# Re-ordered software pipeline of the first cross-attention phase: query/key projection issued earlier on TensorE and ScalarE, layer-norm application moved two tiles ahead on VectorE

A Trainium2 kernel in raw Bass, reviewed for correctness before it was run.

## The reference

~~~python
import numpy as np
import jax
import jax.numpy as jnp
def _softmax(x, axis=-1):
    return jax.nn.softmax(x, axis=axis)
def _gelu(x):
    return jax.nn.gelu(x, approximate=True)
def _silu(x):
    return jax.nn.silu(x)
def _sigmoid(x):
    return jax.nn.sigmoid(x)
def _layernorm(x, axis=-1, eps=1e-05):
    m = jnp.mean(x, axis=axis, keepdims=True)
    v = jnp.var(x, axis=axis, keepdims=True)
    return (x - m) / jnp.sqrt(v + eps)
def _scatter_add(tgt, idx, src, axis=0):
    return tgt.at[idx].add(src)
def _segment_sum(src, seg, n):
    return jax.ops.segment_sum(src, seg, n)
kernel_name = 'mk_flamingo_gated_d2_seqx_r8_2f57c0'
def setup_inputs(seed: int=0):
    np.random.seed(seed)
    _w = jnp.asarray
    def _rec_inputs():
        import jax
        import jax.numpy as jnp
        _rk = jax.random.key(seed)
        x = -0.0003929 + 0.9999 * jax.random.normal(jax.random.fold_in(_rk, 1), (32, 64, 256), jnp.float32)
        _lenS = 64 - jax.random.randint(jax.random.fold_in(_rk, 7), (32,), 0, max(1, 64 // 4) + 1, jnp.int32)
        _lenS2 = 64 - jax.random.randint(jax.random.fold_in(_rk, 8), (32,), 0, max(1, 64 // 4) + 1, jnp.int32)
        _ctx_2048P = jax.random.normal(jax.random.fold_in(_rk, 11), (32, 16, 256), jnp.float32)
        _ctx_2048c = jax.random.dirichlet(jax.random.fold_in(_rk, 511), 0.3 * jnp.ones((16,), jnp.float32), (32, 64))
        _ctx_2048t = jnp.einsum('bsk,bkd->bsd', _ctx_2048c, _ctx_2048P)
        _ctx_2048t = _ctx_2048t * jax.lax.rsqrt(jnp.mean(jnp.square(_ctx_2048t)) + 1e-12) * 0.953939
        ctx_2048 = 2.81802e-05 + 1.00001 * (_ctx_2048t + 0.3 * jax.random.normal(jax.random.fold_in(_rk, 611), (32, 64, 256), jnp.float32))
        _g = jax.random.normal(jax.random.fold_in(_rk, 9001), (2, 2), jnp.float32)
        _g = jnp.sign(_g) * jnp.maximum(jnp.abs(_g), 1.0) + (_g == 0) * 1.0
        g_xattn = _g[0]
        g_ffn = _g[1]
        return (x, ctx_2048, g_xattn, g_ffn)
    x, ctx_2048, g_xattn, g_ffn = _rec_inputs()
    def _L0_xattn_setup():
        import jax, jax.numpy as jnp
        import numpy as np
        NUM_HEADS = 8
        def _proj(W, x):
            return jnp.einsum('oi,bin->bon', W, x)
        def _split_heads(x, h):
            B, D, N = x.shape
            return x.reshape(B, D, h, N // h).transpose(2, 0, 1, 3)
        def _mha(XQ, XK, XV, Wq, Wk, Wv, Wo):
            B, D, N = XQ.shape
            h = NUM_HEADS
            Nh = N // h
            q = _split_heads(_proj(Wq, XQ), h)
            k = _split_heads(_proj(Wk, XK), h)
            v = _split_heads(_proj(Wv, XV), h)
            scores = jnp.einsum('hbdn,hben->hbde', q, k) / jnp.sqrt(jnp.asarray(Nh, q.dtype))
            p = jax.nn.softmax(scores, axis=-1)
            out = jnp.einsum('hbde,hben->hbdn', p, v)
            attn_heads = out.transpose(1, 2, 0, 3).reshape(B, D, N)
            return _proj(Wo, XQ - attn_heads)
        key = jax.random.key(seed)
        ks = jax.random.split(key, 7)
        B, D, N = (16, 64, 256)
        sc = 1.0 / np.sqrt(D)
        return {'X_Query': jax.random.normal(ks[0], (B, D, N), jnp.float32), 'X_Key': jax.random.normal(ks[1], (B, D, N), jnp.float32), 'X_Value': jax.random.normal(ks[2], (B, D, N), jnp.float32), 'W_q': jax.random.normal(ks[3], (D, D), jnp.float32) * sc, 'W_k': jax.random.normal(ks[4], (D, D), jnp.float32) * sc, 'W_v': jax.random.normal(ks[5], (D, D), jnp.float32) * sc, 'W_o': jax.random.normal(ks[6], (D, D), jnp.float32) * sc}
    _L0_xattn_all = _L0_xattn_setup()
    _L0_xattn_in = {k: v for k, v in _L0_xattn_all.items() if k in ('W_q', 'W_k', 'W_v', 'W_o')}
    del _L0_xattn_all
    def _L0_ffn_setup():
        import jax, jax.numpy as jnp
        import numpy as np
        def _sparsify_2to4(h):
            B, S, I = h.shape
            g = h.reshape(B, S, I // 4, 4)
            a = jnp.abs(g)
            _, idx = jax.lax.top_k(a, 2)
            pos = jnp.arange(4)
            mask = (pos == idx[..., 0:1]) | (pos == idx[..., 1:2])
            return (g * mask.astype(g.dtype)).reshape(B, S, I)
        key = jax.random.key(seed)
        k1, k2, k3, k4 = jax.random.split(key, 4)
        B, S, H, I = (4, 256, 256, 1024)
        x = jax.random.normal(k1, (B, S, H), dtype=jnp.float32)
        w_gate = jax.random.normal(k2, (H, I), dtype=jnp.float32) / np.sqrt(H)
        w_up = jax.random.normal(k3, (H, I), dtype=jnp.float32) / np.sqrt(H)
        w_down = jax.random.normal(k4, (I, H), dtype=jnp.float32) / np.sqrt(I)
        return {'x': x, 'w_gate': w_gate, 'w_up': w_up, 'w_down': w_down}
    _L0_ffn_all = _L0_ffn_setup()
    _L0_ffn_in = {k: v for k, v in _L0_ffn_all.items() if k in ('w_gate', 'w_up', 'w_down')}
    del _L0_ffn_all
    def _L1_xattn_setup():
        import jax, jax.numpy as jnp
        import numpy as np
        N_HEAD = 8
        key = jax.random.key(seed)
        k1, k2, k3 = jax.random.split(key, 3)
        B, D, L = (4, 128, 256)
        q = jax.random.normal(k1, (B, D, L), dtype=jnp.float32)
        k = jax.random.normal(k2, (B, D, L), dtype=jnp.float32)
        v = jax.random.normal(k3, (B, D, L), dtype=jnp.float32)
        gamma = jnp.ones((), dtype=jnp.float32)
        return {'q': q, 'k': k, 'v': v, 'gamma': gamma}
    _L1_xattn_all = _L1_xattn_setup()
    _L1_xattn_in = {k: v for k, v in _L1_xattn_all.items() if k in ('gamma',)}
    del _L1_xattn_all
    def _L1_ffn_setup():
        import jax, jax.numpy as jnp
        import numpy as np
        E = 8
        TOP_K = 2
        D = 256
        DE = 176
        DS = 352
        B, S = (2, 256)
        key = jax.random.key(seed)
        ks = jax.random.split(key, 8)
        std = 0.02
        return {'x': jax.random.normal(ks[0], (B, S, D), jnp.float32), 'W_router': jax.random.normal(ks[1], (D, E), jnp.float32) * std, 'We_gate': jax.random.normal(ks[2], (E, D, DE), jnp.float32) * std, 'We_up': jax.random.normal(ks[3], (E, D, DE), jnp.float32) * std, 'We_down': jax.random.normal(ks[4], (E, DE, D), jnp.float32) * std, 'Ws_gate': jax.random.normal(ks[5], (D, DS), jnp.float32) * std, 'Ws_up': jax.random.normal(ks[6], (D, DS), jnp.float32) * std, 'Ws_down': jax.random.normal(ks[7], (DS, D), jnp.float32) * std}
    _L1_ffn_all = _L1_ffn_setup()
    _L1_ffn_in = {k: v for k, v in _L1_ffn_all.items() if k in ('W_router', 'We_gate', 'We_up', 'We_down', 'Ws_gate', 'Ws_up', 'Ws_down')}
    del _L1_ffn_all
    return {'x': x, 'ctx_2048': ctx_2048, 'g_xattn': g_xattn, 'g_ffn': g_ffn, 'L0_xattn_W_q': _L0_xattn_in['W_q'], 'L0_xattn_W_k': _L0_xattn_in['W_k'], 'L0_xattn_W_v': _L0_xattn_in['W_v'], 'L0_xattn_W_o': _L0_xattn_in['W_o'], 'L0_ffn_w_gate': _L0_ffn_in['w_gate'], 'L0_ffn_w_up': _L0_ffn_in['w_up'], 'L0_ffn_w_down': _L0_ffn_in['w_down'], 'L1_xattn_gamma': _L1_xattn_in['gamma'], 'L1_ffn_W_router': _L1_ffn_in['W_router'], 'L1_ffn_We_gate': _L1_ffn_in['We_gate'], 'L1_ffn_We_up': _L1_ffn_in['We_up'], 'L1_ffn_We_down': _L1_ffn_in['We_down'], 'L1_ffn_Ws_gate': _L1_ffn_in['Ws_gate'], 'L1_ffn_Ws_up': _L1_ffn_in['Ws_up'], 'L1_ffn_Ws_down': _L1_ffn_in['Ws_down']}
def reference(x, ctx_2048, g_xattn, g_ffn, L0_xattn_W_q, L0_xattn_W_k, L0_xattn_W_v, L0_xattn_W_o, L0_ffn_w_gate, L0_ffn_w_up, L0_ffn_w_down, L1_xattn_gamma, L1_ffn_W_router, L1_ffn_We_gate, L1_ffn_We_up, L1_ffn_We_down, L1_ffn_Ws_gate, L1_ffn_Ws_up, L1_ffn_Ws_down):
    import jax
    import jax.numpy as jnp
    def _L0_xattn_ref(X_Query, X_Key, X_Value, W_q, W_k, W_v, W_o):
        import jax, jax.numpy as jnp
        import numpy as np
        NUM_HEADS = 8
        def _proj(W, x):
            return jnp.einsum('oi,bin->bon', W, x)
        def _split_heads(x, h):
            B, D, N = x.shape
            return x.reshape(B, D, h, N // h).transpose(2, 0, 1, 3)
        def _mha(XQ, XK, XV, Wq, Wk, Wv, Wo):
            B, D, N = XQ.shape
            h = NUM_HEADS
            Nh = N // h
            q = _split_heads(_proj(Wq, XQ), h)
            k = _split_heads(_proj(Wk, XK), h)
            v = _split_heads(_proj(Wv, XV), h)
            scores = jnp.einsum('hbdn,hben->hbde', q, k) / jnp.sqrt(jnp.asarray(Nh, q.dtype))
            p = jax.nn.softmax(scores, axis=-1)
            out = jnp.einsum('hbde,hben->hbdn', p, v)
            attn_heads = out.transpose(1, 2, 0, 3).reshape(B, D, N)
            return _proj(Wo, XQ - attn_heads)
        return _mha(X_Query, X_Key, X_Value, W_q, W_k, W_v, W_o)
    def _L0_ffn_ref(x, w_gate, w_up, w_down):
        import jax, jax.numpy as jnp
        import numpy as np
        def _sparsify_2to4(h):
            B, S, I = h.shape
            g = h.reshape(B, S, I // 4, 4)
            a = jnp.abs(g)
            _, idx = jax.lax.top_k(a, 2)
            pos = jnp.arange(4)
            mask = (pos == idx[..., 0:1]) | (pos == idx[..., 1:2])
            return (g * mask.astype(g.dtype)).reshape(B, S, I)
        h = jax.nn.silu(jnp.einsum('bsh,hi->bsi', x, w_gate)) * jnp.einsum('bsh,hi->bsi', x, w_up)
        h_sparse = _sparsify_2to4(h)
        return jnp.einsum('bsi,ih->bsh', h_sparse, w_down)
    def _L1_xattn_ref(q, k, v, gamma):
        import jax, jax.numpy as jnp
        import numpy as np
        N_HEAD = 8
        B, Dq, Lq = q.shape
        Dv, Lk = (v.shape[-2], v.shape[-1])
        h = N_HEAD
        dq = Dq // h
        dv = Dv // h
        qh = q.reshape(B, h, dq, Lq)
        kh = k.reshape(B, h, dq, Lk)
        vh = v.reshape(B, h, dv, Lk)
        scale = 1.0 / jnp.sqrt(jnp.asarray(dq, dtype=q.dtype))
        qk = jnp.einsum('bhdq,bhdl->bhql', qh, kh) * scale
        sm = jax.nn.softmax(qk, axis=-1)
        ret = jnp.einsum('bhql,bhdl->bhdq', sm, vh)
        ret = ret.reshape(B, Dv, Lq)
        return gamma * ret
    def _L1_ffn_ref(x, W_router, We_gate, We_up, We_down, Ws_gate, Ws_up, Ws_down):
        import jax, jax.numpy as jnp
        import numpy as np
        E = 8
        TOP_K = 2
        D = 256
        DE = 176
        DS = 352
        B, S = (2, 256)
        b, s, d = x.shape
        shared = jax.nn.silu(x @ Ws_gate) * (x @ Ws_up) @ Ws_down
        scores = jax.nn.softmax(x @ W_router, axis=-1)
        topk_vals, topk_idx = jax.lax.top_k(scores, TOP_K)
        onehot = jax.nn.one_hot(topk_idx, E, dtype=x.dtype)
        combine = jnp.einsum('bsk,bske->bse', topk_vals, onehot)
        combine = combine.reshape(b * s, E)
        xf = x.reshape(b * s, d)
        h = jax.nn.silu(jnp.einsum('td,edh->eth', xf, We_gate)) * jnp.einsum('td,edh->eth', xf, We_up)
        y_all = jnp.einsum('eth,ehd->etd', h, We_down)
        routed = jnp.einsum('etd,te->td', y_all, combine)
        return routed.reshape(b, s, d) + shared
    x = x + jnp.tanh(g_xattn[0]) * _L0_xattn_ref(_layernorm(x, axis=-1), ctx_2048, ctx_2048, L0_xattn_W_q, L0_xattn_W_k, L0_xattn_W_v, L0_xattn_W_o)
    x = x + jnp.tanh(g_ffn[0]) * _L0_ffn_ref(_layernorm(x, axis=-1), L0_ffn_w_gate, L0_ffn_w_up, L0_ffn_w_down)
    x = x + jnp.tanh(g_xattn[1]) * _L1_xattn_ref(_layernorm(x, axis=-1), ctx_2048, ctx_2048, L1_xattn_gamma)
    x = x + jnp.tanh(g_ffn[1]) * _L1_ffn_ref(_layernorm(x, axis=-1), L1_ffn_W_router, L1_ffn_We_gate, L1_ffn_We_up, L1_ffn_We_down, L1_ffn_Ws_gate, L1_ffn_Ws_up, L1_ffn_Ws_down)
    return x
_drawn_inputs = setup_inputs
def setup_inputs(seed=0):
    import zlib
    import numpy as np
    out = dict(_drawn_inputs(seed))
    spreads = {'g_ffn': (-1.0, 0.6)}
    factors = {'L1_ffn_W_router': 8.0,
     'L1_ffn_We_gate': 8.0,
     'L1_ffn_We_up': 8.0,
     'L1_ffn_We_down': 8.0,
     'L1_ffn_Ws_gate': 3.687,
     'L1_ffn_Ws_up': 3.653,
     'L1_ffn_Ws_down': 3.652}
    for name, (base, spread) in spreads.items():
        noise = np.random.default_rng([zlib.crc32(name.encode()), seed]).standard_normal(out[name].shape)
        drawn = base * np.exp(spread * noise) if base else spread * noise
        out[name] = jnp.asarray(drawn.astype(out[name].dtype))
    for name, factor in factors.items():
        out[name] = (out[name] * factor).astype(out[name].dtype)
    return out
~~~

## The kernel before

This version passed the check below.

Parts that the change does not touch are left out, as marked.

~~~python
from contextlib import ExitStack
import concourse.bass as bass
from concourse import mybir
F32 = mybir.dt.float32
F32R = mybir.dt.float32r
BF16 = mybir.dt.bfloat16
ACT = mybir.ActivationFunctionType
ALU = mybir.AluOpType
AX_X = mybir.AxisListType.X
P = 128
BATCH, SEQ, D = 32, 64, 256
TOK = BATCH * SEQ
TILES = TOK // P
DC = D // P
EPS = 1e-5
H0 = 8
N0 = D // H0
SCALE0 = float(N0) ** -0.5
H1 = 8
D1 = SEQ // H1
SCALE1 = float(D1) ** -0.5
UNITS = P // D1
QUADS = UNITS // 4
QROWS = 3 * D1
UROWS = 32
MROW = P - 1
HALF = UNITS // 2
GT = 4
GN = GT * P
GROUPS = TILES // GT
XT = TILES + 1
EARLY, LATE = slice(0, TILES - GT), slice(TILES - GT, XT)
# ... lines 33 to 35 left out
E, DE, DS = 8, 176, 352
I1 = E * DE + DS
CH1 = -(-I1 // P)
CHR = E * DE // P
LASTM = I1 - (CH1 - 1) * P
class Step:
# ... lines 42 to 48 left out
    def inside(self, count):
        return not self.known or 0 <= self.n < count
def run_steps(eng, body, count, lag, unroll, head=0, ahead=0):
    head = max(head, -(-lag // unroll))
    tail = (count - ahead) // unroll
# ... lines 54 to 58 left out
    for n in range(tail * unroll, count + lag):
        body(Step(n // unroll, n % unroll, unroll))
def after(eng, sem, step, per=1, k=None):
    if step.known and step.n < 0:
        return
    eng.wait_ge(sem, step.n * per + (per if k is None else k))
def after_dma(eng, sems, step, transfers=1):
    if step.known and step.rnd < 0:
        return
    eng.wait_ge(sems[step.slot], (step.rnd + 1) * (16 * transfers))
def at(tensor, n):
    if isinstance(n, int):
# ... lines 71 to 84 left out
MEMBERS = (0, 3, 1, 2)
LAST = Step(GROUPS - 1, 0, 1)
# ... lines 87 to 198 left out
def attention0(nc, sem, keep, d):
    x_all, norm, ident, gates = keep["x_all"], keep["norm"], keep["ident"], keep["gates"]
    sel_out, sel_den = keep["sel_out"], keep["sel_den"]
    with ExitStack() as ctx:
        def sb(name, shape, dt):
            return ctx.enter_context(nc.sbuf_tensor(name, shape, dt))
        banks = [ctx.enter_context(nc.psum_tensor(f"a0_bank{i}", [P, 512], F32)) for i in range(8)]
# ... lines 206 to 234 left out
        score_done, smax_ready, shift_ready, prob_ready, den_ready, rden_ready = (
            sem(n) for n in ("score_done", "smax_ready", "shift_ready", "prob_ready", "den_ready", "rden_ready"))
        pt_done, pt_ready, o_done, head_ready, mix_ready, proj_done, x_ready, st_ready = (
            sem(n) for n in ("pt_done", "pt_ready", "o_done", "head_ready", "mix_ready", "proj_done", "x_ready", "st_ready"))
        khi_ready, klo_ready, late_ready, v_odd_ready = sem("khi_ready"), sem("klo_ready"), sem("late_ready"), sem("v_odd_ready")
        def v_copies(s, h):
            r = slice(h * SEQ, (h + 1) * SEQ)
            src = v_ps[r].rearrange("p (b g h n) -> p b g h n", b=2, g=4, h=2)
            return [(v_m[r, s.slot, b, :, h], src[:, b, :, h]) for b in range(2)]
        block = ctx.enter_context(nc.Block())
        @block.sync
        def _(sp):
            def load_x(g):
                tiles = slice(g * GT, (g + 1) * GT)
                sp.dma_start(x_all[:, tiles], d["x"][tiles].rearrange("t p n -> p t n")).then_inc(x_loaded[g], 16)
            load_x(0)
            sp.wait_ge(zeroed, 1)
            for m, w in ((0, "wq"), (1, "wk"), (2, "wo")):
                for b in range(2):
                    r = slice(b * SEQ, (b + 1) * SEQ)
                    sp.dma_start(w_raw[r, m, r], d[w]).then_inc(w_loaded, 16)
            twice = d["wv"].rearrange("(o r) n -> o r n", o=1).to_broadcast([2, SEQ, SEQ])
            for b in range(2):
                sp.dma_start(w_raw[:, 3 + b, b * SEQ:(b + 1) * SEQ], twice).then_inc(w_loaded, 16)
            def step(s):
                if s.inside(TILES):
                    after(sp, qk_done, s.plus(-2))
                    after(sp, v_done, s.plus(-2))
                    after(sp, klo_ready, s.plus(-2))
                    sp.dma_start(ctx_t[:, s.slot], dram_at(d["ctx"], s.n)).then_inc(ctx_loaded[s.slot], 16)
                    if s.known and s.n == 0:
                        load_x(1)
                        for m, g in enumerate(("g_xattn", "g_ffn", "gamma")):
                            w = 2 if m < 2 else 1
                            sp.dma_start(gate_in[:, 2 * m:2 * m + w], d[g]).then_inc(gate_loaded, 16)
                        for g in range(2, GROUPS):
                            load_x(g)
                t = s.plus(-2)
                if t.inside(TILES):
                    after(sp, khi_ready, t)
                    after(sp, klo_ready, t)
                    rows = d["kop"].rearrange("t u r n -> t r u n")
                    rows = rows[t.n] if t.known else rows[bass.ds(t.n, 1)].rearrange("o r u n -> (o r) u n")
                    for part, src in enumerate((k_hi, k_lo, k_hi)):
                        dst = rows[part * D1:(part + 1) * D1].rearrange("r u n -> u r n")
                        sp.dma_start(dst, raw(src[:, t.slot])).then_inc(kop_written[t.slot], 16)
                if s.inside(TILES):
                    a = d["a"][("L0_ffn_w_gate", "L0_ffn_w_up")[s.slot]].rearrange("(c p) i -> p c i", p=P)
                    cols = columns(s.rnd, W0_COLS)
                    sp.dma_start(w0_raw[:, s.slot, :, cols], a[:, :, cols]).then_inc(w0_loaded[s.slot], 16)
            run_steps(sp, step, TILES, 2, 2)
            sp.dma_start(keep["wd0_raw"][:], d["a"]["L0_ffn_w_down"].rearrange("(c p j) n -> p c j n", p=P, j=4)).then_inc(keep["wd0_loaded"], 16)
            for slot in range(2):
                sp.wait_ge(kop_written[slot], 16 * 3 * TILES // 2)
        @block.gpsimd
        def _(pool):
            pool.memset(w_raw[:], 0.0).then_inc(zeroed, 1)
            pool.memset(ident[:], 0.0)
            pool.memset(sel_out[:], 0.0)
            pool.memset(sel_den[:], 0.0).then_inc(ident_steps, 1)
            pool.wait_ge(ident_steps, 1)
            pool.affine_select(out=ident[:], in_=ident[:], compare_op=ALU.not_equal, fill=1.0, base=0,
                               pattern=[[-1, P]], channel_multiplier=1).then_inc(ident_steps, 1)
            pool.memset(k_m[:], 0.0)
            pool.memset(v_m[:], 0.0).then_inc(zeroed, 1)
            v = sel_out[:].rearrange("p (u r) -> p u r", u=4)
            pool.affine_select(out=v, in_=v, compare_op=ALU.not_equal, fill=1.0, base=0,
                               pattern=[[-UROWS, 4], [-1, D1]], channel_multiplier=1)
            v = sel_den[:].rearrange("p (u r) -> p u r", u=4)
            pool.affine_select(out=v, in_=v, compare_op=ALU.not_equal, fill=1.0, base=-D1,
                               pattern=[[-UROWS, 4], [0, D1]], channel_multiplier=1).then_inc(ident_steps, 1)
            pool.memset(x_all[:, TILES:XT], 0.0)
            pool.memset(norm.stats[:, TILES:XT], 0.0)
            pool.memset(norm.eps[:], EPS).then_inc(ident_steps, 1)
            def step(s):
                if s.inside(TILES):
                    after_dma(pool, w0_loaded, s)
                    after(pool, khi_ready, s)
                    after_dma(pool, kop_written, s.plus(-2), 3)
                    pool.tensor_tensor(k_lo[:, s.slot], ctx_t[:, s.slot], raw(k_hi[:, s.slot]), ALU.subtract).then_inc(klo_ready, 1)
                if s.inside(TILES):
                    m, r, n = s.slot, columns(s.rnd, W0_COLS), columns(s.rnd, W0_COLS // 4)
                    src = w0_raw[:, m, :, r].rearrange("p c (g j) -> p c j g", j=4)
                    pool.tensor_copy(w0[0][:, m, :, :, n], src).then_inc(w0_hi, 1)
                    after(pool, w0_hi, s)
                    pool.tensor_tensor(w0[1][:, m, :, :, n], src, raw(w0[0][:, m, :, :, n]), ALU.subtract).then_inc(w0_lo, 1)
                t = s.plus(-1)
                if t.inside(TILES):
                    after(pool, late_ready, t)
                    after(pool, head_ready, t)
                    after(pool, proj_done, t.plus(-2))
                    pool.tensor_tensor(mix[:, t.slot], xn_late[:, t.slot], head[:, t.slot], ALU.subtract).then_inc(mix_ready, 1)
            run_steps(pool, step, TILES, 2, 2)
            pool.wait_ge(w0_lo, TILES)
        @block.scalar
        def _(act):
            act.wait_ge(ident_steps, 4)
            norm.scalar(act, slice(0, GT))
            act.wait_ge(norm.steps, norm.rooted)
            act.wait_ge(zeroed, 2)
            act.wait_ge(wt_done, 1)
            act.activation(w_t[:, 0:4].rearrange("p m n -> p (m n)"), banks[0][:], ACT.Copy)
            act.activation(w_t[:, 4], banks[1][:, 0:P], ACT.Copy).then_inc(wt_ready, 1)
            def projected(s):
                if s.inside(TILES):
                    after(act, qk_done, s)
                    after(act, score_done, s.plus(-2))
                    act.activation(q_t[:, s.slot].rearrange("p c n -> p (c n)"), qk_ps[s.slot][:, 0:D], ACT.Copy).then_inc(q_ready, 1)
                    for h in range(4):
                        r = slice(h * N0, (h + 1) * N0)
                        src = qk_ps[s.slot][r, D:2 * D].rearrange("p (c b e) -> p c b e", c=DC, b=2)
                        op = act.activation(k_m[r, s.slot, :, :, h], src, ACT.Copy)
                    op.then_inc(k_ready, 1)
            def step(s):
                t = s.plus(-1)
                if t.inside(TILES):
                    after(act, pt_done, t)
                    after(act, o_done, t.plus(-2))
                    act.activation(p_t[:, t.slot], pt_ps[:], ACT.Copy).then_inc(pt_ready, 1)
                    after(act, mix_ready, t.plus(-2))
                    act.activation(xn_late[:, t.slot], at(x_all, t.n), ACT.Identity, bias=column(norm.shift, t.n),
                                   scale=column(norm.rstd, t.n)).then_inc(late_ready, 1)
                if s.inside(TILES):
                    after(act, v_done, s)
                    after(act, o_done, s.plus(-2))
                    for out, src in v_copies(s, 1):
                        op = act.activation(out, src, ACT.Copy)
                    op.then_inc(v_odd_ready, 1)
                if s.inside(TILES):
                    after_dma(act, ctx_loaded, s)
                    after_dma(act, kop_written, s.plus(-2), 3)
                    act.activation(k_hi[:, s.slot], ctx_t[:, s.slot], ACT.Copy).then_inc(khi_ready, 1)
                    after(act, shift_ready, s)
                    after(act, pt_done, s.plus(-2))
                    after(act, den_ready, s.plus(-2))
                    act.activation(prob[:, s.slot], shifted[:, s.slot], ACT.Exp, scale=SCALE0).then_inc(prob_ready, 1)
                    projected(s.plus(1))
                    if s.known and s.n == 0:
                        act.wait_ge(gate_loaded, 48)
                        act.activation(gates[:], gate_in[:, 0:4], ACT.Tanh).then_inc(gate_steps, 1)
                    if s.known and s.n == 2:
                        norm.scalar(act, slice(GT, XT))
            projected(Step(0, 0, 2))
            run_steps(act, step, TILES, 2, 2, 2, 1)
            norm.scalar(act, EARLY)
        @block.tensor
        def _(pe):
            pe.wait_ge(w_loaded, 16 * 8)
            pe.wait_ge(ident_steps, 2)
            for m in range(4):
                pe.transpose(banks[0][:, m * P:(m + 1) * P], w_raw[:, m], ident[:])
            pe.transpose(banks[1][:, 0:P], w_raw[:, 4], ident[:]).then_inc(wt_done, 1)
            pe.wait_ge(wt_ready, 1)
            def project(s):
                if s.inside(TILES):
                    after(pe, xn_ready, s)
                    after_dma(pe, ctx_loaded, s)
                    after(pe, q_ready, s.plus(-2))
                    after(pe, k_ready, s.plus(-2))
                    for m, src in ((0, xn), (1, ctx_t)):
                        for c in range(DC):
                            o = (2 * m + c) * P
                            mm = pe.matmul(qk_ps[s.slot][:, o:o + P], lhsT=src[:, s.slot, c * P:(c + 1) * P], rhs=w_t[:, m],
                                           start=True, stop=True)
                    mm.then_inc(qk_done, 1)
            def step(s):
                t, u = s.plus(-1), s.plus(-2)
                if s.inside(TILES):
                    after(pe, v_ready, s.plus(-1))
                    after(pe, v_odd_ready, s.plus(-1))
                    for b in range(2):
                        mm = pe.matmul(v_ps[:, b * D:(b + 1) * D], lhsT=w_t[:, 3 + b], rhs=ctx_t[:, s.slot], start=True, stop=True)
                    mm.then_inc(v_done, 1)
                if t.inside(TILES):
                    after(pe, prob_ready, t)
                    after(pe, pt_ready, t.plus(-1))
                    for hp in range(4):
                        mm = pe.transpose(pt_ps[:, hp * P:(hp + 1) * P], prob[:, t.slot, hp * P:(hp + 1) * P], ident[:])
                    mm.then_inc(pt_done, 1)
                if s.inside(TILES):
                    after(pe, q_ready, s)
                    after(pe, k_ready, s)
                    after(pe, shift_ready, s.plus(-2))
                    for c in range(DC):
                        for b in range(2):
                            mm = pe.matmul(s_ps[s.slot][b * SEQ:(b + 1) * SEQ, c * D:(c + 1) * D],
                                           lhsT=q_t[:, s.slot, c, b * SEQ:(b + 1) * SEQ],
                                           rhs=k_m[:, s.slot, c, b].rearrange("p h e -> p (h e)"),
                                           start=True, stop=True, tile_position=(0, b * SEQ))
                    mm.then_inc(score_done, 1)
                    project(s.plus(1))
                if t.inside(TILES):
                    after(pe, pt_ready, t)
                    after(pe, v_ready, t)
                    after(pe, v_odd_ready, t)
                    after(pe, head_ready, t.plus(-1))
                    for hp in range(4):
                        for b in range(2):
                            mm = pe.matmul(o_ps[b * SEQ:(b + 1) * SEQ, hp * SEQ:(hp + 1) * SEQ],
                                           lhsT=p_t[:, t.slot, hp * P + b * SEQ:hp * P + (b + 1) * SEQ],
                                           rhs=v_m[:, t.slot, b, hp].rearrange("p h n -> p (h n)"),
                                           start=True, stop=True, tile_position=(0, b * SEQ))
                    mm.then_inc(o_done, 1)
                if u.inside(TILES):
                    after(pe, mix_ready, u)
                    after(pe, x_ready, u.plus(-1))
                    pe.matmul(proj_ps[:, 0:D], lhsT=w_t[:, 2], rhs=mix[:, u.slot], start=True, stop=True).then_inc(proj_done, 1)
            project(Step(0, 0, 2))
            run_steps(pe, step, TILES, 2, 2, ahead=1)
        @block.vector
        def _(dve):
            def statistics(g):
                dve.wait_ge(x_loaded[g], 16)
                for t in range(g * GT, (g + 1) * GT):
                    dve.bn_stats(norm.stats[:, t], x_all[:, t]).then_inc(stats0, 1)
            dve.wait_ge(ident_steps, 4)
            statistics(0)
            dve.wait_ge(stats0, GT)
            norm.vector(dve, slice(0, GT))
            dve.wait_ge(zeroed, 2)
            def normalise(n):
                after(dve, qk_done, n.plus(-2))
                norm.apply(dve, xn[:, n.slot], x_all, n.n).then_inc(xn_ready, 1)
            def step(s):
                t, u, n = s.plus(-1), s.plus(-2), s.plus(1)
                if t.inside(TILES):
                    after(dve, prob_ready, t)
                    dve.tensor_reduce(den[:, t.slot], prob[:, t.slot].rearrange("p (h e) -> p h e", h=H0), AX_X, ALU.add).then_inc(den_ready, 1)
                    after(dve, den_ready, t)
                    dve.reciprocal(rden[:, t.slot], den[:, t.slot]).then_inc(rden_ready, 1)
                if s.inside(TILES):
                    after(dve, v_done, s)
                    after(dve, o_done, s.plus(-2))
                    for out, src in v_copies(s, 0):
                        op = dve.tensor_copy(out, src)
                    op.then_inc(v_ready, 1)
                if s.inside(TILES):
                    normalise(n)
                    after(dve, score_done, s)
                    dve.tensor_reduce(smax[:, s.slot], s_ps[s.slot][:].rearrange("p (h e) -> p h e", h=H0), AX_X, ALU.max).then_inc(smax_ready, 1)
                    after(dve, smax_ready, s)
                    after(dve, prob_ready, s.plus(-2))
                    dve.tensor_tensor(shifted[:, s.slot].rearrange("p (h e) -> p h e", h=H0),
                                      s_ps[s.slot][:].rearrange("p (h e) -> p h e", h=H0),
                                      smax[:, s.slot].unsqueeze(2).to_broadcast([P, H0, SEQ]), ALU.subtract).then_inc(shift_ready, 1)
                if s.known and s.n == 2:
                    dve.wait_ge(stats0, TILES)
                    norm.vector(dve, slice(GT, XT), lambda: finished(t, u))
                elif s.known and s.n == TILES:
                    dve.wait_ge(st_ready, EARLY.stop)
                    norm.vector(dve, EARLY, lambda: finished(t, u))
                    normalised(dve, norm, keep["f0_xn"], x_all, Step(0, 0, 1), keep["f0_xn_ready"])
                else:
                    finished(t, u)
                if s.known and s.n < 2:
                    statistics(2 + s.n)
                if s.known and s.n == 1:
                    dve.wait_ge(gate_steps, 1)
                    dve.tensor_tensor(gates[:, 1:2], gates[:, 1:2], gate_in[:, 4:5], ALU.mult).then_inc(gate_steps, 1)
                    dve.wait_ge(gate_steps, 2)
            def finished(t, u):
                if t.inside(TILES):
                    after(dve, mix_ready, t.plus(-2))
                    after(dve, o_done, t)
                    after(dve, rden_ready, t)
                    dve.tensor_tensor(head[:, t.slot].rearrange("p (h n) -> p h n", h=H0),
                                      o_ps[:, 0:D].rearrange("p (h n) -> p h n", h=H0),
                                      rden[:, t.slot].unsqueeze(2).to_broadcast([P, H0, N0]), ALU.mult).then_inc(head_ready, 1)
                if u.inside(TILES):
                    after(dve, proj_done, u)
                    dve.scalar_tensor_tensor(at(x_all, u.n), proj_ps[:, 0:D], gates[:, 0:1], at(x_all, u.n), ALU.mult, ALU.add).then_inc(x_ready, 1)
                    after(dve, x_ready, u)
                    dve.bn_stats(at(norm.stats, u.n), at(x_all, u.n)).then_inc(st_ready, 1)
            normalise(Step(0, 0, 2))
            statistics(1)
            run_steps(dve, step, TILES, 2, 2, 2)
            dve.wait_ge(st_ready, TILES)
def normalised(dve, norm, xn, x_all, g, ready):
    for k in range(GT):
        op = norm.apply(dve, xn[:, k], x_all, g.n * GT + k)
    op.then_inc(ready, 1)
def feed_forward0(nc, sem, keep, d):
    x_all, norm, ident, gates = keep["x_all"], keep["norm"], keep["ident"], keep["gates"]
    w, wd_raw, queries, operands = keep["w0"], keep["wd0_raw"], keep["q"], keep["operands"]
    with ExitStack() as ctx:
        def sb(name, shape, dt):
            return ctx.enter_context(nc.sbuf_tensor(name, shape, dt))
        def pair(name, shape):
            return sb(name + "_hi", shape, F32R), sb(name + "_lo", shape, F32R)
        banks = [ctx.enter_context(nc.psum_tensor(f"f0_bank{i}", [P, 512], F32)) for i in range(8)]
        g_ps, u_ps, down_ps, xt_ps = banks[0:2], banks[2:4], banks[4:6], banks[6:8]
        wd = pair("wd0", [P, QUAD0, 4, D])
        xn, xn_ready = keep["f0_xn"], keep["f0_xn_ready"]
        xt = pair("f0_xt", [P, DC, GN])
        sg = sb("f0_sg", [P, 2, GN], F32)
        hid = keep["w0_raw"][:].rearrange("p m c i -> p (m c i)").rearrange("p (c j n) -> p c j n", c=2, j=4)
        mag = sb("f0_mag", [P, 4, GN], F32)
        beat_a, beat_b, beat_c = (sb(f"f0_beat_{n}", [P, 2, GN], BF16) for n in "abc")
        wins = sb("f0_wins", [P, 4, GN], BF16)
        sums = sb("f0_sums", [P, 4, GN], BF16)
        kept = sb("f0_kept", [P, 4, GN], F32)
        hs = pair("f0_hs", [P, 4, GN])
        whi_ready, w_ready = sem("f0_whi_ready"), sem("f0_w_ready")
        xt_done, xhi_ready, xt_ready = sem("f0_xt_done"), sem("f0_xhi_ready"), sem("f0_xt_ready")
        gate_done, up_done, silu_ready, hid_ready, mag_ready = (
            sem("f0_" + n) for n in ("gate_done", "up_done", "silu_ready", "hid_ready", "mag_ready"))
        beat_ready, wins_ready, sums_ready, kept_ready, hshi_ready, hs_ready = (
            sem("f0_" + n) for n in ("beat_ready", "wins_ready", "sums_ready", "kept_ready", "hshi_ready", "hs_ready"))
        down_done, x_ready, st_ready = sem("f0_down_done"), sem("f0_x_ready"), sem("f0_st_ready")
        block = ctx.enter_context(nc.Block())
        @block.tensor
        def _(pe):
            def transposes(g):
                after(pe, xn_ready, g)
                after(pe, xt_ready, g.plus(-1), DC)
                for dc in range(DC):
                    for k in range(GT):
                        mm = pe.transpose(xt_ps[dc][:, k * P:(k + 1) * P], xn[:, k, dc * P:(dc + 1) * P], ident[:])
                    mm.then_inc(xt_done, 1)
            def hidden(g, c):
                for j in range(4):
                    n = g.n * 8 + c * 4 + j
                    slot = j % 2
                    for m, ps, free, done in ((0, g_ps, silu_ready, gate_done), (1, u_ps, hid_ready, up_done)):
                        if not (g.known and n < 2):
                            pe.wait_ge(free, n - 1)
                        for dc in range(DC):
                            if c == 0 and j == 0 and m == 0:
                                after(pe, xt_ready, g, DC, dc + 1)
                            mm = product3(pe, ps[slot][:], [part[:, m, dc, j, c * P:(c + 1) * P] for part in w],
                                          (xt[0][:, dc], xt[1][:, dc]), dc == 0, dc == DC - 1)
                        mm.then_inc(done, 1)
            def down(g, c):
                if g.known and g.n < 0:
                    return
                if c == 0:
                    after(pe, x_ready, g.plus(-1), GT)
                if g.known and g.n == 0:
                    pe.wait_ge(w_ready, 4 * (c + 1))
                for i, j in enumerate(MEMBERS):
                    pe.wait_ge(hs_ready, g.n * 8 + c * 4 + i + 1)
                    for k in range(GT):
                        cols = slice(k * P, (k + 1) * P)
                        mm = product3(pe, down_ps[k // 2][:, (k % 2) * D:(k % 2 + 1) * D],
                                      (hs[0][:, j, cols], hs[1][:, j, cols]), (wd[0][:, c, j], wd[1][:, c, j]),
                                      c == 0 and i == 0 and k % 2 == 0, c == QUAD0 - 1 and i == 3, skip_group_check=True)
                mm.then_inc(down_done, 1)
            def group(g):
                hidden(g, 0)
                down(g.plus(-1), 1)
                if g is not LAST:
                    transposes(g.plus(1))
                hidden(g, 1)
                down(g, 0)
            transposes(Step(0, 0, 1))
            group(Step(0, 0, 1))
            with pe.Fori(1, GROUPS - 1) as r:
                group(Step(r, 0, 1))
            group(LAST)
            down(Step(GROUPS - 1, 0, 1), 1)
        @block.scalar
        def _(act):
            def xt_high(g):
                after(act, up_done, g.plus(-1), 8)
                for dc in range(DC):
                    after(act, xt_done, g, DC, dc + 1)
                    act.activation(xt[0][:, dc], xt_ps[dc][:], ACT.Copy).then_inc(xhi_ready, 1)
            def hidden_high(s, i):
                n, j = s * 4 + i, MEMBERS[i]
                act.wait_ge(kept_ready, n + 1)
                if not (isinstance(s, int) and s < 1):
                    act.wait_ge(down_done, s)
                act.activation(hs[0][:, j], kept[:, j], ACT.Copy).then_inc(hshi_ready, 1)
            def group(g):
                for c in range(2):
                    s = g.n * 2 + c
                    for j in range(4):
                        n = s * 4 + j
                        first = g.known and g.n == 0 and c == 0
                        if j >= 2 and not first:
                            for i in ((0, 1, 2), (3,))[j - 2]:
                                hidden_high(s - 1, i)
                        act.wait_ge(gate_done, n + 1)
                        if not (first and j < 2):
                            act.wait_ge(hid_ready, n - 1)
                        act.activation(sg[:, j % 2], g_ps[j % 2][:], ACT.Silu).then_inc(silu_ready, 1)
                        act.wait_ge(hid_ready, n + 1)
                        if not first:
                            act.wait_ge(beat_ready, s)
                        act.activation(mag[:, j], hid[:, c, j], ACT.Abs).then_inc(mag_ready, 1)
                if g is not LAST:
                    xt_high(g.plus(1))
            xt_high(Step(0, 0, 1))
            norm.scalar(act, LATE)
            group(Step(0, 0, 1))
            with act.Fori(1, GROUPS - 1) as r:
                group(Step(r, 0, 1))
            group(LAST)
            norm.scalar(act, EARLY)
            act.wait_ge(norm.steps, norm.rooted)
            for tile in range(2):
                queries.high(act, norm, x_all, Step(0, tile, 2))
            for i in range(4):
                hidden_high(2 * GROUPS - 1, i)
        @block.gpsimd
        def _(pool):
            pool.wait_ge(keep["wd0_loaded"], 16)
            for c in range(QUAD0):
# ... lines 643 to 763 left out
def attention1(nc, sem, keep, d):
# ... lines 765 to 769 left out
    PAIRS = UNITS // 2
    FULL = DS // P
    with ExitStack() as ctx:
        def sb(name, shape, dt):
            return ctx.enter_context(nc.sbuf_tensor(name, shape, dt))
        s_ps = [ctx.enter_context(nc.psum_tensor(f"a1_s{i}", [P, 2, 512], F32)) for i in range(2)]
        st_ps = [ctx.enter_context(nc.psum_tensor(f"a1_st{i}", [P, 512], F32)) for i in range(2)]
        pv_ps = ctx.enter_context(nc.psum_tensor("a1_pv", [P, 512], F32))
        misc = ctx.enter_context(nc.psum_tensor("a1_misc", [P, 512], F32))
# ... lines 779 to 797 left out
        BORROWED = 5
# ... lines 799 to 806 left out
        LAG = 3
        FIRST = Step(0, 0, 1)
# ... lines 809 to 825 left out
        def _(sp):
# ... lines 827 to 845 left out
            def load_operands(t, h):
# ... lines 847 to 853 left out
                operands.load_q(sp, d, t, h)
            def step(s):
                maxima(s.plus(-2), 1)
                v = s.plus(-1)
# ... lines 858 to 865 left out
                if s.known and s.n == 0:
                    load_pieces(s)
                    load_shared()
            run_steps(sp, step, TILES, LAG, 2)
        @block.gpsimd
        def _(pool):
# ... lines 872 to 874 left out
            pool.memset(vt[:, :, :, :, D1:D1 + 1], 1.0).then_inc(vt_cleared, 1)
            def step(s):
                n, l, o = s.plus(-1), s.plus(-2), s.plus(-3)
                m = s.plus(1)
# ... lines 879 to 903 left out
                if o.inside(TILES):
# ... lines 905 to 908 left out
                    pool.tensor_tensor(at(x_all, o.n), at(x_all, o.n), att[:], ALU.add).then_inc(x_ready, 1)
            run_steps(pool, step, TILES, LAG, 2)
            pool.wait_ge(split_lo, TILES)
            pool.wait_ge(shared_lo, len(shared))
# ... lines 913 to 915 left out
        def _(act):
            norm.scalar(act, LATE)
            act.wait_ge(norm.steps, norm.rooted)
            def step(s):
                v, t, o = s.plus(-1), s.plus(-2), s.plus(-3)
                def maxima_copied(w_, h):
# ... lines 922 to 932 left out
                for u in range(UNITS):
# ... lines 934 to 964 left out
                    if u in (7, 11, 15):
                        weighted(t, (u - 7) // 4)
            run_steps(act, step, TILES, LAG, 2)
            act.wait_ge(shared_lo, len(shared))
            for dc in range(DC):
# ... lines 970 to 972 left out
        def _(pe):
            def step(s):
                v, t, o = s.plus(-1), s.plus(-2), s.plus(-3)
                def turn(w_, h, before):
# ... lines 977 to 1011 left out
                for u in range(UNITS):
# ... lines 1013 to 1049 left out
                    if u == 14 and v.inside(TILES):
# ... lines 1051 to 1056 left out
                        mm.then_inc(vt_done, 1)
            run_steps(pe, step, TILES, LAG, 2)
            pe.wait_ge(turned.xn_ready, 1)
            pe.wait_ge(smax_ready, TILES * PAIRS)
# ... lines 1061 to 1063 left out
        def _(dve):
# ... lines 1065 to 1067 left out
            norm.vector(dve, LATE)
            def step(s):
                v, t, o, p = s.plus(-1), s.plus(-2), s.plus(-3), s.plus(-4)
                def negated(w_, h):
# ... lines 1072 to 1085 left out
                for j in range(PAIRS):
# ... lines 1087 to 1099 left out
                    if j == 1 and p.inside(TILES):
                        after(dve, x_ready, p)
                        dve.bn_stats(at(norm.stats, p.n), at(x_all, p.n)).then_inc(st_ready, 1)
            run_steps(dve, step, TILES, LAG + 1, 2)
            dve.wait_ge(st_ready, TILES)
def feed_forward1(nc, sem, keep, d):
# ... lines 1106 to 1109 left out
    with ExitStack() as ctx:
        def sb(name, shape, dt):
            return ctx.enter_context(nc.sbuf_tensor(name, shape, dt))
        def pair(name, shape):
            return sb(name + "_hi", shape, F32R), sb(name + "_lo", shape, F32R)
        banks = [ctx.enter_context(nc.psum_tensor(f"f1_bank{i}", [P, 512], F32)) for i in range(8)]
# ... lines 1116 to 1143 left out
        R_STEPS = 11
        SHARED = CH1 - CHR
# ... lines 1146 to 1424 left out
def flamingo(nc, a, out):
    d = {
# ... lines 1427 to 1431 left out
        "kop": nc.dram_tensor("kop_rows", (TILES, UNITS, QROWS, D), F32).ap(),
        "qop": nc.dram_tensor("qop_rows", (2, UNITS, QROWS, D), F32).ap(),
# ... lines 1434 to 1436 left out
    with ExitStack() as ctx:
        def sb(name, shape, dt):
            return ctx.enter_context(nc.sbuf_tensor(name, shape, dt))
        def sem(name):
            return ctx.enter_context(nc.semaphore(name))
# ... lines 1442 to 1451 left out
        with ExitStack() as early:
            keep["w0_raw"] = early.enter_context(nc.sbuf_tensor("w0_raw", [P, 2, DC, I0], F32))
            keep["wd0_raw"] = early.enter_context(nc.sbuf_tensor("wd0_raw", [P, QUAD0, 4, D], F32))
            keep["w0"] = [early.enter_context(nc.sbuf_tensor(n, [P, 2, DC, 4, I0 // 4], F32R)) for n in ("w0_hi", "w0_lo")]
            keep["w0_loaded"] = [sem("w0_loaded0"), sem("w0_loaded1")]
            keep["wd0_loaded"] = sem("wd0_loaded")
            keep["f0_xn"] = early.enter_context(nc.sbuf_tensor("f0_xn", [P, GT, D], F32))
# ... lines 1459 to 1466 left out
_INS = ['x', 'ctx_2048', 'g_xattn', 'g_ffn', 'L0_xattn_W_q', 'L0_xattn_W_k', 'L0_xattn_W_v', 'L0_xattn_W_o',
        'L0_ffn_w_gate', 'L0_ffn_w_up', 'L0_ffn_w_down', 'L1_xattn_gamma', 'L1_ffn_W_router', 'L1_ffn_We_gate',
        'L1_ffn_We_up', 'L1_ffn_We_down', 'L1_ffn_Ws_gate', 'L1_ffn_Ws_up', 'L1_ffn_Ws_down']
def kernel(**inputs):
# ... lines 1471 to 1476 left out
    for name in _INS:
# ... lines 1478 to 1481 left out
        args[name] = nc.dram_tensor(f"in_{name}", a.shape, _mybir.dt.from_np(a.dtype), kind="ExternalInput").ap()
    out = nc.dram_tensor("out_x", (BATCH, SEQ, D), F32, kind="ExternalOutput").ap()
# ... lines 1484 to 1487 left out
~~~

## The change

The change shortens the critical path of each `attention0` step. TensorE projects tile s+1 straight after the V matmuls, and ScalarE evacuates that projection before it waits for the scores of tile s. VectorE keeps up by normalising tile s+2 after it has handed over the shifted scores of tile s, with tiles 0 and 1 normalised in the prologue. The last round is peeled with `ahead=1`, so no tile past the end is touched.

~~~diff
--- before.py
+++ after.py
@@ -363,13 +363,13 @@
                 if s.inside(TILES):
                     after_dma(act, ctx_loaded, s)
                     after_dma(act, kop_written, s.plus(-2), 3)
                     act.activation(k_hi[:, s.slot], ctx_t[:, s.slot], ACT.Copy).then_inc(khi_ready, 1)
+                    projected(s.plus(1))
                     after(act, shift_ready, s)
                     after(act, pt_done, s.plus(-2))
                     after(act, den_ready, s.plus(-2))
                     act.activation(prob[:, s.slot], shifted[:, s.slot], ACT.Exp, scale=SCALE0).then_inc(prob_ready, 1)
-                    projected(s.plus(1))
                     if s.known and s.n == 0:
                         act.wait_ge(gate_loaded, 48)
                         act.activation(gates[:], gate_in[:, 0:4], ACT.Tanh).then_inc(gate_steps, 1)
                     if s.known and s.n == 2:
@@ -404,8 +404,9 @@
                     after(pe, v_odd_ready, s.plus(-1))
                     for b in range(2):
                         mm = pe.matmul(v_ps[:, b * D:(b + 1) * D], lhsT=w_t[:, 3 + b], rhs=ctx_t[:, s.slot], start=True, stop=True)
                     mm.then_inc(v_done, 1)
+                    project(s.plus(1))
                 if t.inside(TILES):
                     after(pe, prob_ready, t)
                     after(pe, pt_ready, t.plus(-1))
                     for hp in range(4):
@@ -421,9 +422,8 @@
                                            lhsT=q_t[:, s.slot, c, b * SEQ:(b + 1) * SEQ],
                                            rhs=k_m[:, s.slot, c, b].rearrange("p h e -> p (h e)"),
                                            start=True, stop=True, tile_position=(0, b * SEQ))
                     mm.then_inc(score_done, 1)
-                    project(s.plus(1))
                 if t.inside(TILES):
                     after(pe, pt_ready, t)
                     after(pe, v_ready, t)
                     after(pe, v_odd_ready, t)
@@ -468,16 +468,17 @@
                     for out, src in v_copies(s, 0):
                         op = dve.tensor_copy(out, src)
                     op.then_inc(v_ready, 1)
                 if s.inside(TILES):
-                    normalise(n)
                     after(dve, score_done, s)
                     dve.tensor_reduce(smax[:, s.slot], s_ps[s.slot][:].rearrange("p (h e) -> p h e", h=H0), AX_X, ALU.max).then_inc(smax_ready, 1)
                     after(dve, smax_ready, s)
                     after(dve, prob_ready, s.plus(-2))
                     dve.tensor_tensor(shifted[:, s.slot].rearrange("p (h e) -> p h e", h=H0),
                                       s_ps[s.slot][:].rearrange("p (h e) -> p h e", h=H0),
                                       smax[:, s.slot].unsqueeze(2).to_broadcast([P, H0, SEQ]), ALU.subtract).then_inc(shift_ready, 1)
+                    if s.plus(2).inside(TILES):
+                        normalise(s.plus(2))
                 if s.known and s.n == 2:
                     dve.wait_ge(stats0, TILES)
                     norm.vector(dve, slice(GT, XT), lambda: finished(t, u))
                 elif s.known and s.n == TILES:
@@ -505,10 +506,11 @@
                     dve.scalar_tensor_tensor(at(x_all, u.n), proj_ps[:, 0:D], gates[:, 0:1], at(x_all, u.n), ALU.mult, ALU.add).then_inc(x_ready, 1)
                     after(dve, x_ready, u)
                     dve.bn_stats(at(norm.stats, u.n), at(x_all, u.n)).then_inc(st_ready, 1)
             normalise(Step(0, 0, 2))
+            normalise(Step(0, 1, 2))
             statistics(1)
-            run_steps(dve, step, TILES, 2, 2, 2)
+            run_steps(dve, step, TILES, 2, 2, 2, 1)
             dve.wait_ge(st_ready, TILES)
 def normalised(dve, norm, xn, x_all, g, ready):
     for k in range(GT):
         op = norm.apply(dve, xn[:, k], x_all, g.n * GT + k)
~~~

## The check

The check is the build for the chip, then a run in the instruction-level simulator with its race detector on. The run must end, and the outputs must be finite and agree with the reference within bounds. The ways it can end:

A. it passes
B. a data race: two accesses to the same memory (SBUF, PSUM or DRAM) that nothing orders, a PSUM bank conflict among them
C. a semaphore race: a wait that different increments can meet, or an increment or clear that is not ordered with a wait and can change what the wait sees
D. deadlock or hang: instructions wait on each other for ever, whether the build finds the cycle, the simulator stops, or the run times out
E. NaN or inf turns up in an output or on the way
F. wrong values: finite, but they differ from the reference by more than the check allows
G. a read of memory that was never written or still holds another tile's data, or an access out of bounds
H. the build refuses the kernel: no space, an operand or instruction that the hardware rules do not allow, or a check of the builder such as low-precision accumulation
I. the chip stops the program with an error

## The review, before the run

**Least trusted place: VectorE step 2.** `normalise(s.plus(2))` calls `norm.apply(...)`, which needs tile s+2's per-partition scale and shift. ScalarE reads the same values as `column(norm.rstd, t.n)` and `column(norm.shift, t.n)`. These columns are filled in two batches.
- The prologue runs `norm.vector(dve, slice(0, GT))`, which covers tiles 0 to 3.
- Step 2 runs `norm.vector(dve, slice(GT, XT), ...)`, which covers tiles 4 to 16.

The old code called `normalise(s+1)`. Step 2 used tile 3, and step 3 used tile 4 after the second batch. The new order by trip is:
- The prologue normalises tiles 0 and 1, step 0 normalises tile 2 and step 1 normalises tile 3. All lie inside the first batch.
- Step 2 normalises tile 4. The call stands in the block above `if s.known and s.n == 2: dve.wait_ge(stats0, TILES)`, so it executes before the batch that computes tile 4.

`head` is 2 rounds of 2, so step 2 is unrolled and takes this path. The `inside(TILES)` guard tests only the end of the range. `after(dve, qk_done, n.plus(-2))` protects only the `xn` slot.

The only visible memsets on the norm buffers are `norm.stats[:, TILES:XT]` and `norm.eps`. `bn_stats` for tile 4 has run by then, but its root, reciprocal and shift have not. ScalarE's matching `norm.scalar(act, slice(GT, XT))` comes at the end of its own step 2. Column 4 therefore still holds the simulator's NaN fill, and `xn` for tile 4 becomes NaN. That NaN passes through `project(4)` into the queries, the scores and x. The body of `norm.apply` is not shown. A hidden wait inside it would instead stall VectorE ahead of the code that satisfies it.

**Checked and found safe**
- `xn` slots: the write for s+2 waits for `qk_done` of s, the last reader. `project(s+1)` waits for `xn_ready` of s+1, issued in VectorE step s-1.
- `qk_ps`: `project(s+1)` still waits for `q_ready` and `k_ready` of s-1 before it reuses the bank.
- `q_t` and `k_m`: `projected(s+1)` waits for `qk_done` of s+1 and `score_done` of s-1. Moving it ahead of the Exp removes no guard.
- `ctx_t`: load s+1 waits for `qk_done`, `v_done` and `klo_ready` of s-1. The producers of all three sit in step s-1 or earlier on their engines.
- Cycles: in step s ScalarE now waits for `qk_done(s+1)` before Exp(s). TensorE issues that after V(s), which needs only the V copies of s-1. Its other needs are `xn_ready(s+1)` (VectorE step s-1), `ctx_loaded(s+1)`, and `q_ready` and `k_ready` of s-1 (ScalarE step s-2). `klo(s-1)` needs `khi(s-1)` from ScalarE step s-1. No edge points forward.
- TensorE transposes of t need `prob_ready(s-1)`, set in ScalarE step s-1. Scores(s) follow, so shift and Exp(s) can proceed.
- Loop bounds: `ahead=1` gives tail = 15 // 2 = 7. The device loop covers steps 4 to 13, and s+2 is at most 15. Steps 14 to 17 are unrolled, and steps 14 and 15 skip the call.
- Counts: `xn_ready` gets 16 increments instead of 17, and its largest wait in the code shown is 16.
- First steps: `normalise(Step(0, 1, 2))` has a known negative predecessor, so `after` returns without a wait.
- `x_all`: the residual write of tile u cannot meet a read of tile s+2.
- PSUM shapes, dtypes and `tile_position` are unchanged, so the build should accept the kernel.

The simulator fills never-written memory with NaN rather than refusing the read, so a NaN is the likelier first report. An explicit uninitialised-read message is the main alternative.

Chances: A 3%, B 3%, C 1%, D 4%, E 58%, F 2%, G 27%, H 1%, I 1%.

Forecast: E

## The result

The version read memory that it had not written, or went out of bounds.

~~~text
RuntimeError: Attempt to read data for sbuf tensor ln_rstd (id: 14) accessed memory that's uninitialized
~~~

## The repair

A later version passed the same check. Against the failing version:

~~~diff
--- before.py
+++ after.py
@@ -470,23 +470,24 @@
                     op.then_inc(v_ready, 1)
                 if s.inside(TILES):
                     after(dve, score_done, s)
                     dve.tensor_reduce(smax[:, s.slot], s_ps[s.slot][:].rearrange("p (h e) -> p h e", h=H0), AX_X, ALU.max).then_inc(smax_ready, 1)
                     after(dve, smax_ready, s)
                     after(dve, prob_ready, s.plus(-2))
                     dve.tensor_tensor(shifted[:, s.slot].rearrange("p (h e) -> p h e", h=H0),
                                       s_ps[s.slot][:].rearrange("p (h e) -> p h e", h=H0),
                                       smax[:, s.slot].unsqueeze(2).to_broadcast([P, H0, SEQ]), ALU.subtract).then_inc(shift_ready, 1)
-                    if s.plus(2).inside(TILES):
+                    if s.plus(2).inside(TILES) and not (s.known and s.n == 2):
                         normalise(s.plus(2))
                 if s.known and s.n == 2:
                     dve.wait_ge(stats0, TILES)
                     norm.vector(dve, slice(GT, XT), lambda: finished(t, u))
+                    normalise(s.plus(2))
                 elif s.known and s.n == TILES:
                     dve.wait_ge(st_ready, EARLY.stop)
                     norm.vector(dve, EARLY, lambda: finished(t, u))
                     normalised(dve, norm, keep["f0_xn"], x_all, Step(0, 0, 1), keep["f0_xn_ready"])
                 else:
                     finished(t, u)
                 if s.known and s.n < 2:
                     statistics(2 + s.n)
                 if s.known and s.n == 1:
~~~

## Which parts matter

Each of these was run through the same check:

- only the part of the repair at lines 479 to 479 (from `if s.plus(2).inside(TILES):`) of the failing version: deadlocked ("DeadlockException: Deadlock detected! / simulate(): machine quiescent with 6 timeline(s) still parked — deadlock: /   core 0 I-260: parked on SemWait { wait: SyncWait { sync_type: semaphore, id: 154, ant_name: Some("khi_ready"), wait_mode: sem_ge_reg, wait_value: None, wait_reg: Some("Pool_tmp_257") }, receive_overhead_ns: 8 }")
- only the part of the repair at lines 484 to 484 (from `elif s.known and s.n == TILES:`) of the failing version: read memory that it had not written, or went out of bounds, as before

## Why

**Fault.** The change moves layer-norm application from tile s+1 to tile s+2 on VectorE. The per-tile factors that it reads are still produced in the same two batches.

- The prologue's `norm.vector(dve, slice(0, GT))` covers tiles 0 to 3, since `GT = 4`.
- Step 2's `norm.vector(dve, slice(GT, XT), lambda: finished(t, u))` covers tile 4 and up.

The old `normalise(n)`, with n = s+1, used tile 3 in step 2 and reached tile 4 in step 3, after the second batch. In the new code the prologue normalises tiles 0 and 1, step 0 tile 2, step 1 tile 3 and step 2 tile 4. The new lines

`if s.plus(2).inside(TILES):`
`normalise(s.plus(2))`

stand above `if s.known and s.n == 2:` in the same body. On one engine's stream, tile 4 is therefore normalised before the batch that makes its factors. The guard tests no more than the range of tile numbers, and the `qk_done` wait in `normalise` protects only the reuse of the `xn` slot. The read of tile 4's column finds bytes that were never written, and the simulator stops with "Attempt to read data for sbuf tensor ln_rstd (id: 14) accessed memory that's uninitialized".

**Repair.** It has two parts, and each was run alone.

- The guard `and not (s.known and s.n == 2)` removes the early read. Alone it deadlocks, because tile 4 is then never normalised.
- The added `normalise(s.plus(2))` after `norm.vector` puts tile 4 behind its factors. Alone it fails as before, because the early call is still there.

Together they move one call past its producer. That cures the fault; it does not silence the check. Neither part is idle.

**The deadlock of the guard alone, counted out.** Tiles 0 to 3 bring `xn_ready` to 4.

- In TensorE's step 3 the order is V matmuls, `project(s.plus(1))`, transposes of tile 2, scores of tile 3. The projection of tile 4 waits for `xn_ready` to reach 5.
- In VectorE's step 3 the order is the wait for `score_done` of tile 3, then the shift, then the normalisation of tile 5. That last call would be the fifth increment.

TensorE therefore waits for an increment that VectorE issues only after scores that TensorE issues later.

ScalarE's step 3 opens with a wait for `pt_done` of tile 2, whose transposes stand behind the blocked projection. ScalarE never reaches the `khi_ready` increment of tile 3. GpSimd needs that increment early in its own step 3, which fits the printed `khi_ready` park. The message does not give the step.

**Not settled.** The bodies of `norm.apply`, `norm.vector` and `norm.scalar` are among the lines left out. Which instruction writes each `ln_rstd` column is therefore not shown, nor is the instruction that made the refused read. The runs of the two parts still place the fault at the call for tile 4.

## On a chip

It would do harm: in VectorE's program the normalisation of tile 4 stands ahead of the batch that produces its factors, so a chip would use whatever bytes lay in that column and carry them into the output. This rests on the code order and the run; the Trainium skill's page "PSUM — Partial Sum Buffer" says the VectorE queue is strict FIFO, while what unwritten SBUF would hold there is shown by nothing.

## The review in hindsight

The review named the cause and chose another letter. It counted out the trips, found that "Step 2 normalises tile 4", and saw that the call stands above the block that computes tile 4's factors. It also noted that `inside(TILES)` and the `qk_done` wait guard other things. The runs of the repair's parts confirm that account.

The choice of E rests on "The simulator fills never-written memory with NaN rather than refusing the read". The run contradicts the second half: the read of `ln_rstd` itself was refused. The review assumed that the fill would be read and carried through `project(4)`, and kept G at 27%.

No kernel line says which report the simulator gives. The unwritten read comes before any NaN it could produce, and ending G names such a read; the code alone did not settle whether the simulator would refuse it.

The remark that a hidden wait inside `norm.apply` would stall VectorE was fair caution about lines left out. The checks of slots, counts and cycles fit the repaired version, which keeps the new order on TensorE and ScalarE and passed.

## What to carry to other kernels

When a pipeline stage is moved one tile further ahead, list every input of that stage and the trip in which each is produced, including tables filled in batches. Check the trip at a batch boundary: a call that was one step behind its producer can land just above it in the same step. If a call whose increment other engines wait for is skipped in one trip, check that it is issued elsewhere; here the guard alone turned the bad read into a deadlock.
